# A change to a kernel

A Trainium2 kernel in Tile for eight cores. Each change is traced through the code before it is run; then its result is given, and at the end why.

## The inputs

From the reference program:

~~~python
kernel_name = 'mk_macaron_d1_jaxref_r8_930874'
~~~

The reference program's inputs, by name, type and shape, before any split over the cores:

~~~text
L0_attn_x: bfloat16 [32, 256, 128]
L0_attn_W_qkv: bfloat16 [128, 384]
L0_attn_W_out: bfloat16 [128, 128]
L0_ffn_router_w: bfloat16 [8, 128]
L0_ffn_w1: bfloat16 [128, 1536]
L0_ffn_w2: bfloat16 [1536, 128]
~~~

## The kernel

This version passes the check below.

~~~python
import numpy as np
import concourse.bass as bass
from concourse import mybir
F16 = mybir.dt.float16
BF = mybir.dt.bfloat16
F32 = mybir.dt.float32
ALU = mybir.AluOpType
AF = mybir.ActivationFunctionType
NB = 4
T = 256
WIDTHS = [128] * 4 + [256] * 4
CHUNK_EXPERT = [e for e in range(8) for _ in range(WIDTHS[e] // 128)]
NCH = len(CHUNK_EXPERT)
SUM_SCALE = 1.0 / T
H_SCALE = 0.5
Y_SCALE = 0.5 / H_SCALE ** 2
ORDER = """
    Y100 R10 H100 H101 H100 H101 xT H100 H102 xT H105 H102 H101 setup H105 R10 R10 H102 H103 setup R10 R10 H104 R10
    H103 R10 R10 R10 R10 H105 H104 R11 H103 H113 R10 H114 R10 H113 R11 H104 R10 W H114 W R10 R10 H112 R11 R10 R11 R10
    H110 H112 H114 W R11 W R10 R10 W H110 R10 R11 H125 R10 R11 R10 R11 H112 H132 H125 T1011 R11 T1000 H113 H132 T1010
    T1000 R11 H111 T1100 R11 H123 T1010 R11 H111 T1000 T1001 R11 H123 H110 H132 H111 T1010 R11 R11 T1011 T1001 H125
    H115 R11 H123 T1011 T1001 R11 T1100 H115 T1011 T1101 T1100 T1110 R11 H121 R11 F100 R11 T1110 H124 H121 H115 AT0
    Y110 T1100 R11 H124 AT0 T1110 AT0 H120 R11 H121 AT0 H124 H133 H120 AT0 AT0 H133 T1111 AT0 H122 T1211 T1111 H134
    H122 AT0 T1101 H120 H134 T1210 AT0 H130 T1101 T1200 H133 H135 AT0 H130 H122 T1101 AT0 H135 T1111 AT0 T1200 T1210
    F110 H131 H135 T1210 AT0 AT1 T1201 H130 H131 AT0 T1211 H134 AT1 T1301 AT0 AT0 AT1 Y120 T1201 T1200 AT1 T1210 H131
    AT0 AT1 AT1 T1211 T1201 AT1 AT0 AT0 T1211 AT0 T1311 AT0 AT1 T1300 F120 AT1 AT0 T1300 AT2 Y130 AT0 T1301 AT2 AT1
    AT0 T1300 AT1 T1301 AT1 AT2 T1311 AT0 AT2 AT1 T1310 AT2 T1311 AT0 AT1 T1310 AT2 W AT0 W AT1 AT1 H200 AT2 H203 H200
    R20 AT1 R20 AT2 T1310 H203 AT2 H200 H205 R20 AT1 H203 H205 H202 R20 AT1 AT1 T1301 H202 R20 H205 H201 R20 AT2 T1311
    AT1 R20 H201 H204 F130 R20 AT1 H204 H202 AT2 Y200 AT2 W W R20 AT2 W AT1 AT3 R20 W AT2 AT1 W H204 W R20 AT3 AT2 W W
    AT1 R20 R20 AT2 AT3 R20 AT1 R20 H201 AT3 W R20 R20 W AT1 R20 AT2 AT3 AT3 R20 H212 R20 AT3 H214 T2010 T2010 H212
    H214 R21 R21 AT3 T2010 AT2 T2000 H214 T2000 R21 H213 R21 AT3 R21 H215 R21 R21 R21 T2000 AT2 AT2 T2011 T2011 H215
    H213 T2000 T2011 AT3 T2010 H212 T2001 AT3 R21 AT3 AT2 H211 AT3 R21 AT2 T2001 H213 H211 H210 W R21 AT2 AT3 T2001
    H211 R21 R21 T2011 AT2 H215 R21 AT3 W AT3 W R21 W AT2 W W F200 R21 R21 H210 R21 AT2 AT3 F200 Y210 R21 AT2 AT3 H210
    R21 AT3 H225 AT3 R22 AT3 R22 H220 H225 T2110 T2100 R22 R22 R22 T2110 H220 R22 T2100 H224 H225 T2110 AT3 R22 R22
    H223 H220 R22 T2100 AT3 H224 T2110 R22 H223 T2101 T2101 R22 AT3 H222 H223 R22 R22 H221 T2101 AT3 H224 W W R22 H222
    H221 AT3 T2101 R22 AT3 T2111 H221 R22 R22 R22 H233 R22 R22 H232 T2111 H233 R23 H222 R23 T2210 H232 H231 H233 R23
    T2111 R23 T2210 H232 H231 H234 T2211 R23 H234 R23 H231 H235 F210 R23 T2201 T2211 R23 T2200 R23 Y220 H235 H230
    T2200 T2201 R23 F210 H230 H235 R23 H234 T2200 R23 R23 H230 T2210 T2201 R23 R23 T2310 R23 R23 T2311 T2310 T2201 R23
    T2311 T2211 R23 R23 T2300 T2310 F220 T2301 T2311 F220 T2300 Y231 T2310 T2301 T2311 T2300 W W T2301 W W F231 W Y230
    T2300 T2301 F230 F230 F231
""".split()
POOL_SQUARES = """
    H100 H102 H104 H105 H110 H114 H115 H122 H124 H125 H131 H135 H200 H201 H202 H204 H205 H210 H212 H213 H215 H221 H222
    H224 H225 H232 H235
""".split()
ACT_HALVES = """
    T1011 T1100 T1101 T1210 T1211 T1301 T1311 T2000 T2010 T2011 T2101 T2110 T2201
""".split()
DVE_COPIES = """
    AT0.6 AT0.8 AT1.6 AT2.26 AT2.6 AT2.8 AT3.20 F120.0 F231.0 H100.1 H101.1 H105.1 H114.1 H115.1 H120.1 H124.1 H201.1
    H214.1 H215.1 H222.1 H224.1
""".split()
def input_shard_spec():
    return {"L0_attn_x": (("core_a", "core_b", "hbm"), None, None)}
def _bf16(a):
    import ml_dtypes
    return np.asarray(a, np.float32).astype(ml_dtypes.bfloat16)
def _const_bf():
    ident = np.eye(128)
    center = np.eye(128) - 1.0 / 128
    ones = np.full((128, 2), 1.0 / 128)
    return _bf16(np.concatenate([ident, center, ones], 1))
def _const_f16():
    ident = np.eye(128, dtype=np.float32)
    inv = 1.0 / 500000.0 ** (np.arange(0, 8, 2, dtype=np.float32) / 8)
    t = 2 * np.arange(128)[:, None] + np.arange(2)[None, :]
    ang = t.astype(np.float32)[:, :, None] * inv[None, None, :]
    ang = np.tile(np.concatenate([ang, ang], -1), (1, 1, 16))
    cos, sin = np.cos(ang), np.sin(ang) * np.tile(np.repeat([-1.0, 1.0], 4), 16)
    sc = 8 ** -0.5
    cs = np.concatenate([cos * sc, cos, sin * sc, sin], -1).reshape(128, 1024)
    c = np.arange(128)
    blk = (c[:, None] // 8 == c[None, :] // 8) * SUM_SCALE
    return np.concatenate([ident, ident / Y_SCALE, cs, blk, blk], 1).astype(np.float16)
def kernel(tc, ins, outs):
    nc = tc.nc
    x, out = ins["L0_attn_x"], outs[0]
    with (
        tc.sbuf_pool(name="const", bufs=1) as cp,
        tc.sbuf_pool(name="work", bufs=1) as wp,
        tc.sbuf_pool(name="keep", bufs=1) as kp,
        tc.psum_pool(name="ph", bufs=2) as ph,
        tc.psum_pool(name="pt", bufs=2) as pt,
        tc.psum_pool(name="pm", bufs=1) as pm,
    ):
        nc.scalar.preload_act_table_set("natural_log_exp_and_others")
        w1 = cp.tile([128, 1536], BF, name="w1")
        nc.scalar.dma_start(out=w1[:, 0:512], in_=ins["L0_ffn_w1"][:, 0:512])
        nc.scalar.dma_start(out=w1[:, 512:1536], in_=ins["L0_ffn_w1"][:, 512:1536])
        cb = cp.tile([128, 258], BF, name="cb")
        nc.sync.dma_start(out=cb[:], in_=nc.inline_tensor(_const_bf(), name="ctab_bf")[:, :])
        identb, center, onesb = cb[:, 0:128], cb[:, 128:256], cb[:, 256:257]
        x_sb = kp.tile([128, NB, 2, 128], BF, name="x_sb")
        xv = x[:, :, :].rearrange("b (p n) d -> p b n d", n=2)
        nc.sync.dma_start(out=x_sb[:, 0:2], in_=xv[:, 0:2])
        rw = cp.tile([8, 128], BF, name="rw")
        nc.sync.dma_start(out=rw[:], in_=ins["L0_ffn_router_w"][:, :])
        const = cp.tile([128, 1536], F16, name="const")
        cdram = nc.inline_tensor(_const_f16(), name="ctab")
        nc.sync.dma_start(out=const[:, 0:256], in_=cdram[:, 0:256])
        nc.sync.dma_start(out=x_sb[:, 2:4], in_=xv[:, 2:4])
        ident, identy = const[:, 0:128], const[:, 128:256]
        cs = const[:, 256:1280].rearrange("p (n c) -> p n c", n=2)
        kvmask = const[:, 1280:1536]
        w2 = cp.tile([128, NCH, 128], BF, name="w2")
        nc.scalar.dma_start(out=w2[:], in_=ins["L0_ffn_w2"].rearrange("(c p) d -> p c d", p=128))
        wqkv = cp.tile([128, 384], BF, name="wqkv")
        nc.sync.dma_start(out=wqkv[:], in_=ins["L0_attn_W_qkv"][:, :])
        nc.sync.dma_start(out=const[:, 256:1536], in_=cdram[:, 256:1536])
        wout = cp.tile([128, 128], BF, name="wout")
        nc.sync.dma_start(out=wout[:], in_=ins["L0_attn_W_out"][:, :])
        eps = cp.tile([128, 1], F32, name="eps")
        nc.gpsimd.memset(eps[:], 1e-5)
        zero = cp.tile([128, 512], BF, name="zero")
        nc.vector.memset(zero[:], 0.0)
        warm = pt.tile([128, 512], F32, name="warm", tag="ye")
        for i in range(7):
            nc.tensor.matmul(warm[:], lhsT=zero[:, 0:128], rhs=zero[:], start=True, stop=True)
        xT0 = kp.tile([128, 2, 4, 128], F16, name="xT0")
        w1c = cp.tile([128, 1536], F16, name="w1c")
        def transpose_x(grp):
            tp = pm.tile([128, 4, 128], BF, name=f"tp{grp}", tag="m0")
            for n in range(4):
                nc.tensor.transpose(tp[:, n], x_sb[:, 2 * grp + n // 2, n % 2], identb)
            yield
            nc.vector.tensor_copy(xT0[:, grp], tp[:])
            yield
        def center_w1(k, eng):
            wps = ph.tile([128, 512], F32, name=f"wps{k}", tag="h") if k < 2 else pt.tile([128, 512], F32, name=f"wps{k}", tag="ye")
            nc.tensor.matmul(wps[:], lhsT=center, rhs=w1[:, k * 512:(k + 1) * 512], start=True, stop=True)
            dst = w1c[:, k * 512:(k + 1) * 512]
            if eng is nc.scalar:
                nc.scalar.activation(dst, wps[:], AF.Copy, scale=H_SCALE)
            else:
                eng.tensor_scalar(dst, wps[:], H_SCALE, None, ALU.mult)
        list(transpose_x(0))
        center_w1(0, nc.scalar)
        center_w1(1, nc.vector)
        center_w1(2, nc.scalar)
        def router_weights():
            rst = wp.tile([8, 6], F32, name="rst")
            rmv = wp.tile([8, 2], F32, name="rmv")
            nc.vector.bn_stats(rst[:], rw[:])
            nc.vector.bn_aggr(rmv[:], rst[:])
            rwc = wp.tile([8, 128], F32, name="rwc")
            nc.vector.tensor_scalar(rwc[:], rw[:], rmv[:, 0:1], None, ALU.subtract)
            rwh = wp.tile([8, 2, 128], F16, name="rwh")
            nc.vector.tensor_copy(rwh[:, 0], rwc[:])
            nc.vector.tensor_tensor(rwh[:, 1], rwc[:], rwh[:, 0], ALU.subtract)
            rwt_ps = pm.tile([128, 2, 8], F16, name="rwt_ps", tag="m0")
            for i in range(2):
                nc.tensor.transpose(rwt_ps[:, i], rwh[:, i], ident[0:8, 0:8])
            nc.vector.tensor_copy(rwt[:], rwt_ps[:])
        wall = cp.tile([128, 384], F16, name="wall")
        qkv = [kp.tile([128, 2, 512], F16, name=f"qkv{b}") for b in range(NB)]
        for b in range(NB):
            nc.gpsimd.memset(qkv[b][:, :, 384:512], 1.0)
        def setup_attn():
            wps = pm.tile([128, 384], F32, name="wqps", tag="m0")
            nc.tensor.matmul(wps[:], lhsT=center, rhs=wqkv[:], start=True, stop=True)
            yield
            nc.scalar.activation(wall[:], wps[:], AF.Copy)
            yield
        open_y = []
        def keep_warm():
            while True:
                if open_y:
                    nc.tensor.matmul(open_y[0], lhsT=zero[:, 0:128], rhs=zero[:, 0:open_y[0].shape[1] * 128], start=False, stop=False)
                yield
        def stream_tag(b):
            return f"m{b % 3}"
        def squares(xT, nt, xc, name):
            sq = wp.tile([128, nt, 128], BF, name=f"sq{name}")
            nc.scalar.activation(sq[:].rearrange("p n t -> p (n t)"), xc, AF.Square)
            return sq
        def stats(sq, nt, st, name):
            for i in range(nt):
                nc.tensor.matmul(st[:, i:i + 1], lhsT=sq[:, i], rhs=onesb, start=True, stop=True)
            yield
            lv = wp.tile([128, nt], F32, name=f"lv{name}")
            nc.scalar.activation(lv[:], st, AF.Ln, bias=eps[:])
            yield
            rs = wp.tile([128, nt], F32, name=f"rs{name}")
            nc.scalar.activation(rs[:], lv[:], AF.Exp, scale=-0.5)
            yield
            return lv, rs
        def router(xT, nt, c, name, tag=None):
            w = nt * 128
            if nt == 2:
                ps = pm.tile([128, w + 9 * nt], F32, name=f"xc{name}", tag=tag)
                xc, st, lg = ps[:, 0:w], ps[:, w:w + nt], ps[:, w + nt:]
            else:
                ps = pm.tile([128, w], F32, name=f"xc{name}", tag="m2")
                ps2 = pm.tile([128, 9 * nt], F32, name=f"lg{name}", tag="m1")
                xc, st, lg = ps[:], ps2[:, 0:nt], ps2[:, nt:]
            lg = lg.rearrange("p (n e) -> p n e", e=8)
            nc.tensor.matmul(xc, lhsT=center, rhs=xT.rearrange("p n t -> p (n t)"), start=True, stop=True)
            yield
            for i in range(nt):
                nc.tensor.matmul(lg[:, i], lhsT=xT[:, i], rhs=rwt[:, 0], start=True, stop=False)
                nc.tensor.matmul(lg[:, i], lhsT=xT[:, i], rhs=rwt[:, 1], start=False, stop=True)
            yield
            sq = squares(xT, nt, xc, name)
            yield
            z = wp.tile([128, nt, 16], F32, name=f"z{name}")
            nc.vector.tensor_copy(z[:, :, 0:8], lg)
            yield
            for i in range(nt):
                nc.vector.max(z[:, i, 8:16], z[:, i, 0:8])
                yield
            mask = wp.tile([128, nt, 8], F32, name=f"mask{name}")
            nc.vector.tensor_tensor(mask[:], z[:, :, 0:8], z[:, :, 9:10].to_broadcast([128, nt, 8]), ALU.is_ge)
            yield
            lv, rs = yield from stats(sq, nt, st, name)
            p = wp.tile([128, nt, 10], F32, name=f"p{name}")
            nc.vector.tensor_tensor(p[:], z[:, :, 0:10], rs[:, :, None].to_broadcast([128, nt, 10]), ALU.mult)
            yield
            nc.scalar.activation(p[:], p[:], AF.Exp, scale=-1.0)
            yield
            nc.scalar.activation(rs[:], lv[:], AF.Exp, scale=-1.0)
            yield
            nc.vector.tensor_scalar(p[:], p[:], 1e30, 1.0, ALU.min, ALU.add)
            yield
            nc.vector.reciprocal(p[:], p[:])
            yield
            den = wp.tile([128, nt], F32, name=f"den{name}")
            nc.vector.scalar_tensor_tensor(den[:], p[:, :, 8], 1e-20, p[:, :, 9], ALU.add, ALU.add)
            yield
            nc.vector.tensor_tensor(mask[:], p[:, :, 0:8], mask[:], ALU.mult)
            yield
            nc.vector.reciprocal(den[:], den[:])
            yield
            nc.vector.tensor_tensor(den[:], den[:], rs[:], ALU.mult)
            yield
            nc.vector.tensor_tensor(c, mask[:], den[:, :, None].to_broadcast([128, nt, 8]), ALU.mult)
            yield
        def hidden(xT, g, k, pool, tag):
            h = ph.tile([128, 2, T], F32, name=f"h{tag}{k}", tag="h")
            for i in range(2):
                c = 2 * k + i
                nc.tensor.matmul(h[:, i], lhsT=w1c[:, c * 128:(c + 1) * 128], rhs=xT.rearrange("p n t -> p (n t)"), start=True, stop=True)
            yield
            r = wp.tile([128, 2, T], F16, name=f"r{tag}{k}", tag=f"r_{tag}", bufs=4)
            if f"H{tag}{k}.1" in DVE_COPIES:
                nc.vector.tensor_scalar(r[:], h[:], 0.0, None, ALU.max)
            else:
                nc.scalar.activation(r[:], h[:], AF.Relu)
            yield
            eng = nc.gpsimd if pool else nc.vector
            eng.tensor_tensor(g[:, 2 * k:2 * k + 2], r[:], r[:], ALU.mult)
            yield
        def combine_half(y, g, c, t, half, final, by_act, late, ffn, tag):
            cc = c[:, t, half * 4:half * 4 + 4]
            diag = ident
            if by_act:
                dg = wp.tile([128, 4, 128], F16, name=f"dg{tag}{t}{half}", tag=f"dg{tag}{t}{half}")
                nc.gpsimd.tensor_tensor(dg[:], ident[:, None, :].to_broadcast([128, 4, 128]), cc[:, :, None].to_broadcast([128, 4, 128]), ALU.mult)
                yield
            ye = pt.tile([128, 4, 128], F32, name=f"ye{tag}{t}{half}", tag="ye")
            for k in ((0, 1, 2, 3) if half == 0 else range(4, NCH)):
                e = CHUNK_EXPERT[k]
                nc.tensor.matmul(ye[:, e % 4], lhsT=g[:, k, t * 128:(t + 1) * 128], rhs=w2[:, k],
                                 start=(k == 0 or CHUNK_EXPERT[k - 1] != e), stop=(k == NCH - 1 or CHUNK_EXPERT[k + 1] != e))
            yield
            pe = wp.tile([128, 4, 128], F16, name=f"pe{tag}{t}{half}", tag=f"pe_{tag}", bufs=4 if late else 3)
            if by_act or (late and half):
                nc.scalar.activation(pe[:], ye[:], AF.Copy)
            elif late:
                nc.vector.tensor_copy(pe[:], ye[:])
            else:
                nc.vector.tensor_tensor(pe[:], ye[:], cc[:, :, None].to_broadcast([128, 4, 128]), ALU.mult)
            yield
            if late:
                for e in range(4):
                    if half:
                        nc.scalar.activation(pe[:, e], pe[:, e], AF.Copy, scale=cc[:, e:e + 1])
                    else:
                        nc.vector.tensor_scalar(pe[:, e], pe[:, e], cc[:, e:e + 1], None, ALU.mult)
                yield
            for e in range(4):
                diag = dg[:, e] if by_act else ident
                lhsT, rhs = (pe[:, e], diag) if ffn == 1 else (diag, pe[:, e])
                nc.tensor.matmul(y[0][:, t], lhsT=lhsT, rhs=rhs, start=False, stop=(final and e == 3))
            if final:
                open_y.clear()
            yield
        def evacuate(task, step, dst, src, scale=None):
            if f"{task}.{step}" not in DVE_COPIES:
                nc.scalar.activation(dst, src, AF.Copy, scale=1.0 if scale is None else scale)
            elif scale is None:
                nc.vector.tensor_copy(dst, src)
            else:
                nc.vector.tensor_scalar(dst, src, scale, None, ALU.mult)
        def attn(xT, x2, name):
            tag = stream_tag(int(name))
            ps = pm.tile([128, 258], F32, name=f"xcb{name}", tag=tag)
            nc.tensor.matmul(ps[:, 0:256], lhsT=center, rhs=xT.rearrange("p n t -> p (n t)"), start=True, stop=True)
            yield
            sq = squares(xT, 2, ps[:, 0:256], f"b{name}")
            yield
            _, rs = yield from stats(sq, 2, ps[:, 256:258], f"b{name}")
            qv = qkv[int(name)]
            for n in range(2):
                qkps = pm.tile([128, 384], F32, name=f"qkps{name}{n}", tag=tag)
                nc.tensor.matmul(qkps[:], lhsT=xT[:, n], rhs=wall[:], start=True, stop=True)
                yield
                evacuate(f"AT{name}", 6 + 2 * n, qv[:, n, 0:384], qkps[:], rs[:, n:n + 1])
                yield
            qk = wp.tile([128, 2, 256], F16, name=f"qk{name}", tag=f"qk_{name}", bufs=1)
            rot = wp.tile([128, 2, 256], F16, name=f"rot{name}", tag=f"rot_{name}", bufs=1)
            nc.vector.tensor_tensor(qk[:], qv[:, :, 0:256], cs[:, :, 0:256], ALU.mult)
            yield
            src, sn, dst = (a.rearrange("p n (h s j) -> p n h s j", s=2, j=4) for a in (qv[:, :, 0:256], cs[:, :, 256:512], rot[:]))
            for i in range(2):
                nc.vector.tensor_tensor(dst[:, :, :, i], src[:, :, :, 1 - i], sn[:, :, :, i], ALU.mult)
                yield
            nc.vector.tensor_tensor(qk[:], qk[:], rot[:], ALU.add)
            yield
            ex = wp.tile([128, 2, 256], F16, name=f"ex{name}", tag=f"ex_{name}", bufs=1)
            nc.vector.tensor_scalar(ex[:], qk[:], 0.0, None, ALU.min)
            yield
            nc.vector.tensor_scalar(qk[:], qk[:], 0.0, None, ALU.max)
            yield
            nc.scalar.activation(ex[:], ex[:], AF.Exp)
            yield
            f = wp.tile([128, 2, 256], F16, name=f"f{name}", tag=f"f_{name}", bufs=1)
            nc.vector.tensor_tensor(f[:], qk[:], ex[:], ALU.add)
            yield
            kq = pm.tile([128, 512], F32, name=f"kq{name}", tag=tag)
            kv, qtp = kq[:, 0:256], kq[:, 256:512].rearrange("p (n t) -> p n t", n=2)
            for n in range(2):
                nc.tensor.matmul(kv, lhsT=f[:, n, 128:256], rhs=qv[:, n, 256:512], start=(n == 0), stop=(n == 1))
            yield
            for n in range(2):
                nc.tensor.matmul(qtp[:, n], lhsT=f[:, n, 0:128], rhs=ident, start=True, stop=True)
            yield
            kvm = wp.tile([128, 256], F16, name=f"kvm{name}", tag=f"kvm_{name}", bufs=1)
            nc.vector.tensor_tensor(kvm[:], kv, kvmask, ALU.mult)
            yield
            qt = wp.tile([128, 256], F16, name=f"qt{name}", tag=f"qt_{name}", bufs=1)
            evacuate(f"AT{name}", 20, qt[:], kq[:, 256:512])
            yield
            nd = pm.tile([128, 2, 256], F32, name=f"nd{name}", tag=tag)
            nc.tensor.matmul(nd[:, 1], lhsT=kvm[:, 128:256], rhs=qt[:], start=True, stop=True)
            nc.tensor.matmul(nd[:, 0], lhsT=kvm[:, 0:128], rhs=qt[:], start=True, stop=True)
            yield
            rec = wp.tile([128, 256], F32, name=f"rec{name}", tag=f"rec_{name}", bufs=1)
            nc.scalar.activation(rec[:], nd[:, 1], AF.Ln)
            yield
            nc.scalar.activation(rec[:], rec[:], AF.Exp, scale=-1.0)
            yield
            ot = wp.tile([128, 256], F16, name=f"ot{name}", tag=f"ot_{name}", bufs=1)
            nc.vector.scalar_tensor_tensor(ot[:], rec[:], 1e6 / SUM_SCALE, nd[:, 0], ALU.min, ALU.mult)
            yield
            ap = pm.tile([128, 2, 128], F32, name=f"ap{name}", tag=tag)
            nc.tensor.matmul(ap[:], lhsT=ident, rhs=xT, start=True, stop=False)
            nc.tensor.matmul(ap[:], lhsT=wout[:], rhs=ot[:], start=False, stop=True)
            yield
            evacuate(f"AT{name}", 26, x2, ap[:])
            yield
        def start1(y, xT, b):
            y.append(pt.tile([128, 2, 128], F32, name=f"ya{b}", tag="y", bufs=1))
            nc.tensor.matmul(y[0][:], lhsT=identy, rhs=xT, start=True, stop=False)
            open_y[:] = [y[0][:]]
            yield
        def end1(y, x1, b):
            evacuate(f"F1{b}0", 0, x1, y[0][:], Y_SCALE)
            yield
        PARTS = {b: ((0,), (1,)) if b == NB - 1 else ((0, 1),) for b in range(NB)}
        every = [kp.tile([128, 8, 2, 128], BF, name=f"every{b}") for b in range(NB)]
        recv = {}
        def start2(y, x2, b, part):
            y.append(pt.tile([128, 2, 128], F32, name=f"yc{b}{part[0]}", tag="y", bufs=1))
            for t in part:
                nc.tensor.matmul(y[0][:, t], lhsT=x2[:, t], rhs=identy, start=(t == part[0]), stop=False)
            open_y[:] = [y[0][:, part[0]:part[-1] + 1]]
            yield
        def end2(y, b, part, cc):
            n0, n = part[0], len(part)
            mine = kp.tile([128, n, 128], BF, name=f"mine{b}{n0}")
            evacuate(f"F2{b}{n0}", 0, mine[:], y[0][:, n0:n0 + n], Y_SCALE)
            yield
            dst = every[b][:, :, n0:n0 + n].rearrange("p r n d -> p r (n d)")
            cc.remote_dma_broadcast_einops(dst, mine[:].rearrange("p n d -> p (n d)"), remote_sem=recv[b, n0], repeat="R p f -> S p R f")
            cc.wait_inc(recv[b, n0], 16, acquire=[dst])
            if part == PARTS[b][-1]:
                nc.sync.dma_start(out=out.rearrange("(r b) (p n) d -> b p r n d", b=NB, n=2)[b], in_=every[b][:])
            yield
        def tiles(name):
            return [kp.tile([128, 2, 128], F16, name=f"{name}{b}") for b in range(NB)]
        x1, x2 = tiles("x1_"), tiles("x2_")
        g1 = [kp.tile([128, NCH, T], F16, name=f"g1_{b}") for b in range(NB)]
        g2 = g1
        c1 = [kp.tile([128, 4, 8], F16, name=f"c1_{g}") for g in range(2)]
        c2 = [kp.tile([128, 2, 8], F32 if b == 3 else F16, name=f"c2_{b}") for b in range(NB)]
        def x0(b):
            return xT0[:, b // 2, 2 * (b % 2):2 * (b % 2) + 2]
        rwt = cp.tile([128, 2, 8], F16, name="rwt")
        router_weights()
        tasks = {
            "xT": transpose_x(1), "setup": setup_attn(),
            "R10": router(xT0[:, 0], 4, c1[0][:], "a0"), "R11": router(xT0[:, 1], 4, c1[1][:], "a1"),
        }
        sends = [(b, p[0]) for b in range(NB) for p in PARTS[b]]
        engines = {mybir.EngineType.PE, mybir.EngineType.Pool, mybir.EngineType.Activation, mybir.EngineType.DVE}
        with (
            tc.collective(replica_groups=[list(range(8))], shared_outs=[e[:] for e in every], sems=len(sends)) as cc,
            tc.manual_schedule(engines=engines),
        ):
            recv.update(zip(sends, cc.sems))
            for b in range(NB):
                tasks[f"AT{b}"] = attn(x1[b][:], x2[b][:], f"{b}")
                tasks[f"R2{b}"] = router(x2[b][:], 2, c2[b][:], f"c{b}", stream_tag(b))
                for ffn, xT, g in ((1, x0(b), g1[b]), (2, x2[b][:], g2[b])):
                    for k in range(6):
                        t = f"H{ffn}{b}{k}"
                        tasks[t] = hidden(xT, g, k, t in POOL_SQUARES, f"{ffn}{b}")
                    c = c1[b // 2][:, 2 * (b % 2):2 * (b % 2) + 2] if ffn == 1 else c2[b][:]
                    for part in ((0, 1),) if ffn == 1 else PARTS[b]:
                        y, p = [], f"{ffn}{b}{part[0]}"
                        tasks["Y" + p] = start1(y, xT, b) if ffn == 1 else start2(y, xT, b, part)
                        tasks["F" + p] = end1(y, x1[b][:], b) if ffn == 1 else end2(y, b, part, cc)
                        for half in range(2):
                            for n in part:
                                t = f"T{ffn}{b}{n}{half}"
                                tasks[t] = combine_half(y, g, c, n, half, half == 1 and n == part[-1], t in ACT_HALVES,
                                                        ffn == 2 and b == NB - 1, ffn, f"{ffn}{b}")
            tasks["W"] = keep_warm()
            for t in ORDER:
                next(tasks[t])
~~~

## The check

Each version is built for the chip and then run in the instruction-level simulator with its race detector on. The run must end, and the outputs must be finite and agree with the reference within bounds. A version can fail by a data race, a semaphore race, a deadlock, NaN or inf, wrong values, a read of memory that it has not written, or a refusal by the build. The simulator fills memory that was never written with NaN and refuses most reads of bytes that still belong to an earlier tile. Tile gives a tile its slot at its first write; tiles of one tag take their slots in the order in which the code first writes them, while other ready work may be reordered; a deadlock over slots is found when the kernel is built. The race detector takes semaphore waits and drains, with what follows from them, as order. Queue order serves between TensorE's matmuls and transposes, except in the row-tile case below; on another engine it does not order a compute instruction's write after an earlier compute instruction's read, whatever the distance. It also counts as data races, when nothing orders them, two engines on one PSUM bank and 32-partition quadrant, reads included; two matmuls from different row tiles of one tiling mode into one bank and quadrant; and two Pool instructions in which different Q7 cores both read or both write the same 16 partitions, the cores being counted from each operand's start partition. A wait on an engine's compute instruction covers its earlier compute instructions. Most reads of SBUF or PSUM bytes last written under another tensor's name are refused, padding included.

## Change 1, to the kernel above

~~~diff
--- before.py
+++ after.py
@@ -15,40 +15,40 @@
 H_SCALE = 0.5
 Y_SCALE = 0.5 / H_SCALE ** 2
 ORDER = """
-    Y100 R10 H100 H101 H100 H101 xT H100 H102 xT H105 H102 H101 setup H105 R10 R10 H102 H103 setup R10 R10 H104 R10
-    H103 R10 R10 R10 R10 H105 H104 R11 H103 H113 R10 H114 R10 H113 R11 H104 R10 W H114 W R10 R10 H112 R11 R10 R11 R10
-    H110 H112 H114 W R11 W R10 R10 W H110 R10 R11 H125 R10 R11 R10 R11 H112 H132 H125 T1011 R11 T1000 H113 H132 T1010
-    T1000 R11 H111 T1100 R11 H123 T1010 R11 H111 T1000 T1001 R11 H123 H110 H132 H111 T1010 R11 R11 T1011 T1001 H125
-    H115 R11 H123 T1011 T1001 R11 T1100 H115 T1011 T1101 T1100 T1110 R11 H121 R11 F100 R11 T1110 H124 H121 H115 AT0
-    Y110 T1100 R11 H124 AT0 T1110 AT0 H120 R11 H121 AT0 H124 H133 H120 AT0 AT0 H133 T1111 AT0 H122 T1211 T1111 H134
-    H122 AT0 T1101 H120 H134 T1210 AT0 H130 T1101 T1200 H133 H135 AT0 H130 H122 T1101 AT0 H135 T1111 AT0 T1200 T1210
-    F110 H131 H135 T1210 AT0 AT1 T1201 H130 H131 AT0 T1211 H134 AT1 T1301 AT0 AT0 AT1 Y120 T1201 T1200 AT1 T1210 H131
-    AT0 AT1 AT1 T1211 T1201 AT1 AT0 AT0 T1211 AT0 T1311 AT0 AT1 T1300 F120 AT1 AT0 T1300 AT2 Y130 AT0 T1301 AT2 AT1
-    AT0 T1300 AT1 T1301 AT1 AT2 T1311 AT0 AT2 AT1 T1310 AT2 T1311 AT0 AT1 T1310 AT2 W AT0 W AT1 AT1 H200 AT2 H203 H200
-    R20 AT1 R20 AT2 T1310 H203 AT2 H200 H205 R20 AT1 H203 H205 H202 R20 AT1 AT1 T1301 H202 R20 H205 H201 R20 AT2 T1311
-    AT1 R20 H201 H204 F130 R20 AT1 H204 H202 AT2 Y200 AT2 W W R20 AT2 W AT1 AT3 R20 W AT2 AT1 W H204 W R20 AT3 AT2 W W
-    AT1 R20 R20 AT2 AT3 R20 AT1 R20 H201 AT3 W R20 R20 W AT1 R20 AT2 AT3 AT3 R20 H212 R20 AT3 H214 T2010 T2010 H212
-    H214 R21 R21 AT3 T2010 AT2 T2000 H214 T2000 R21 H213 R21 AT3 R21 H215 R21 R21 R21 T2000 AT2 AT2 T2011 T2011 H215
-    H213 T2000 T2011 AT3 T2010 H212 T2001 AT3 R21 AT3 AT2 H211 AT3 R21 AT2 T2001 H213 H211 H210 W R21 AT2 AT3 T2001
-    H211 R21 R21 T2011 AT2 H215 R21 AT3 W AT3 W R21 W AT2 W W F200 R21 R21 H210 R21 AT2 AT3 F200 Y210 R21 AT2 AT3 H210
-    R21 AT3 H225 AT3 R22 AT3 R22 H220 H225 T2110 T2100 R22 R22 R22 T2110 H220 R22 T2100 H224 H225 T2110 AT3 R22 R22
-    H223 H220 R22 T2100 AT3 H224 T2110 R22 H223 T2101 T2101 R22 AT3 H222 H223 R22 R22 H221 T2101 AT3 H224 W W R22 H222
-    H221 AT3 T2101 R22 AT3 T2111 H221 R22 R22 R22 H233 R22 R22 H232 T2111 H233 R23 H222 R23 T2210 H232 H231 H233 R23
-    T2111 R23 T2210 H232 H231 H234 T2211 R23 H234 R23 H231 H235 F210 R23 T2201 T2211 R23 T2200 R23 Y220 H235 H230
-    T2200 T2201 R23 F210 H230 H235 R23 H234 T2200 R23 R23 H230 T2210 T2201 R23 R23 T2310 R23 R23 T2311 T2310 T2201 R23
-    T2311 T2211 R23 R23 T2300 T2310 F220 T2301 T2311 F220 T2300 Y231 T2310 T2301 T2311 T2300 W W T2301 W W F231 W Y230
-    T2300 T2301 F230 F230 F231
+    Y100 R10 H101 H100 H101 H100 H103 setup H101 H103 H105 H100 W setup H105 H103 R10 R10 T1010 T1000 R10 R10 xT R10
+    R10 R10 H102 H105 R10 R10 xT H104 R10 H102 R11 R10 H104 R11 R10 H102 H113 R11 R11 H104 H112 R11 R10 R11 W R11 R10
+    R11 H113 R10 R11 R11 W R10 W R11 H112 H113 H114 R10 R10 R10 W R11 R10 H114 R10 H123 R11 T1000 R11 H112 R11 H110
+    H123 T1010 T1000 T1001 R11 H110 D1100 T1010 T1001 T1011 D1110 H115 R11 H110 T1001 T1011 H115 H111 W R11 R11 H111
+    R11 T1011 H114 H123 H132 R11 H115 F100 H125 H132 R11 H111 AT0 T1111 D1211 H125 AT0 T1100 H132 T1111 AT0 Y110 H121
+    AT0 T1100 H120 T1110 AT0 H125 H120 AT0 T1100 T1110 AT0 T1101 H121 H120 H124 D1210 T1101 AT0 T1110 H124 H121 H122
+    AT0 T1101 H122 T1111 H124 H134 AT0 D1200 F110 T1200 AT0 H134 H135 AT0 D1310 H122 AT1 T1200 T1210 AT0 H133 H134 AT1
+    H135 Y120 T1200 T1210 AT1 T1201 AT0 AT1 H133 D1300 AT1 AT1 T1211 AT0 AT0 T1201 H133 T1210 AT1 H130 AT0 H131 T1211
+    H135 AT1 AT0 H130 H131 AT0 T1201 AT1 AT0 T1211 H131 T1301 AT0 H130 F120 AT1 AT0 AT1 AT2 AT1 Y130 AT0 T1311 T1301
+    AT2 AT0 AT1 AT2 T1300 AT2 AT0 AT2 AT2 AT1 T1300 T1311 AT0 AT2 T1300 AT0 T1310 AT1 AT1 AT2 H203 AT2 H200 AT1 R20
+    H203 R20 AT2 AT1 H200 AT2 AT1 H203 H205 AT1 R20 R20 H204 H205 AT1 T1310 AT1 R20 H200 H205 H204 H202 R20 T1310 AT2
+    AT1 R20 R20 T1301 AT2 H202 H201 H204 AT2 T1311 R20 H201 AT2 W W F130 W W R20 AT1 H202 H201 Y200 AT2 AT3 R20 AT1
+    T2010 R20 R20 T2000 AT3 AT2 AT1 R20 AT3 R20 AT2 AT3 AT1 AT2 AT3 R20 AT3 R20 R20 H214 AT2 AT3 H212 R20 AT2 R21 H214
+    R21 R20 H212 AT3 AT2 D2010 T2010 H213 H212 T2000 D2000 H215 T2011 R21 R21 H215 D2001 H213 T2000 T2011 T2010 AT3
+    H214 T2001 AT2 H215 H211 R21 AT2 R21 AT3 H210 H213 T2001 R21 R21 W AT3 W AT2 R21 H211 T2001 AT3 T2011 R21 AT3 H210
+    T2101 R21 AT3 F200 H211 AT2 H210 R21 R21 T2111 AT3 AT3 R21 R21 Y210 AT2 W R21 R21 W R21 F200 AT3 H224 R21 R22 R22
+    R21 H225 H224 T2101 D2111 AT3 T2111 AT3 H220 AT3 H224 R22 T2100 R22 AT3 H225 T2110 T2100 H220 AT3 H225 H221 R22
+    R22 AT3 T2100 R22 H221 R22 H222 AT3 W T2110 W D2110 AT3 H223 R22 H221 H222 H220 AT3 T2110 R22 H223 AT3 T2101 R22
+    T2111 H222 H232 H223 R22 R22 F210 T2210 H232 R22 R23 R23 R22 Y220 H231 R23 R23 R22 R22 H232 H233 R22 R23 H231 R22
+    T2201 R23 R22 R23 T2210 H233 R23 H234 F210 R23 D2200 T2201 H230 H234 T2200 D2211 H231 R23 H230 H235 R23 H234 T2211
+    H233 T2200 H230 R23 H235 R23 T2200 T2310 R23 T2211 T2210 H235 T2201 R23 T2310 T2311 R23 T2211 R23 R23 T2311 T2300
+    R23 R23 W F220 T2310 T2301 T2311 F220 T2300 Y231 T2310 T2301 T2311 T2300 W W T2301 W W F231 W W Y230 T2300 T2301
+    F230 F230 F231
 """.split()
 POOL_SQUARES = """
-    H100 H102 H104 H105 H110 H114 H115 H122 H124 H125 H131 H135 H200 H201 H202 H204 H205 H210 H212 H213 H215 H221 H222
-    H224 H225 H232 H235
+    H103 H104 H105 H110 H112 H113 H121 H123 H125 H131 H132 H133 H134 H200 H202 H203 H204 H210 H213 H214 H220 H223 H224
+    H225 H232 H233
 """.split()
 ACT_HALVES = """
-    T1011 T1100 T1101 T1210 T1211 T1301 T1311 T2000 T2010 T2011 T2101 T2110 T2201
+    T1100 T1110 T1200 T1210 T1211 T1300 T1310 T2000 T2001 T2010 T2110 T2111 T2200 T2211
 """.split()
 DVE_COPIES = """
-    AT0.6 AT0.8 AT1.6 AT2.26 AT2.6 AT2.8 AT3.20 F120.0 F231.0 H100.1 H101.1 H105.1 H114.1 H115.1 H120.1 H124.1 H201.1
-    H214.1 H215.1 H222.1 H224.1
+    AT0.26 AT0.6 AT0.8 AT1.26 AT2.20 AT3.20 AT3.26 F130.0 F210.0 F231.0 H100.1 H101.1 H102.1 H105.1 H110.1 H125.1
+    H131.1 H133.1 H135.1 H205.1 H212.1 H215.1 H221.1 H235.1
 """.split()
 def input_shard_spec():
     return {"L0_attn_x": (("core_a", "core_b", "hbm"), None, None)}
@@ -249,13 +249,13 @@
             eng = nc.gpsimd if pool else nc.vector
             eng.tensor_tensor(g[:, 2 * k:2 * k + 2], r[:], r[:], ALU.mult)
             yield
-        def combine_half(y, g, c, t, half, final, by_act, late, ffn, tag):
+        def diagonals(c, t, half, dg, name):
+            dg.append(wp.tile([128, 4, 128], F16, name="dg" + name))
+            nc.gpsimd.affine_select(dg[0][:], c[:, t, half * 4:half * 4 + 4, None].to_broadcast([128, 4, 128]),
+                                    [[0, 4], [1, 128]], ALU.is_equal, nothing, base=0, channel_multiplier=-1)
+            yield
+        def combine_half(y, g, c, t, half, final, dg, late, ffn, tag):
             cc = c[:, t, half * 4:half * 4 + 4]
-            diag = ident
-            if by_act:
-                dg = wp.tile([128, 4, 128], F16, name=f"dg{tag}{t}{half}", tag=f"dg{tag}{t}{half}")
-                nc.gpsimd.tensor_tensor(dg[:], ident[:, None, :].to_broadcast([128, 4, 128]), cc[:, :, None].to_broadcast([128, 4, 128]), ALU.mult)
-                yield
             ye = pt.tile([128, 4, 128], F32, name=f"ye{tag}{t}{half}", tag="ye")
             for k in ((0, 1, 2, 3) if half == 0 else range(4, NCH)):
                 e = CHUNK_EXPERT[k]
@@ -263,7 +263,7 @@
                                  start=(k == 0 or CHUNK_EXPERT[k - 1] != e), stop=(k == NCH - 1 or CHUNK_EXPERT[k + 1] != e))
             yield
             pe = wp.tile([128, 4, 128], F16, name=f"pe{tag}{t}{half}", tag=f"pe_{tag}", bufs=4 if late else 3)
-            if by_act or (late and half):
+            if dg is not None or (late and half):
                 nc.scalar.activation(pe[:], ye[:], AF.Copy)
             elif late:
                 nc.vector.tensor_copy(pe[:], ye[:])
@@ -278,7 +278,7 @@
                         nc.vector.tensor_scalar(pe[:, e], pe[:, e], cc[:, e:e + 1], None, ALU.mult)
                 yield
             for e in range(4):
-                diag = dg[:, e] if by_act else ident
+                diag = dg[0][:, e] if dg is not None else ident
                 lhsT, rhs = (pe[:, e], diag) if ffn == 1 else (diag, pe[:, e])
                 nc.tensor.matmul(y[0][:, t], lhsT=lhsT, rhs=rhs, start=False, stop=(final and e == 3))
             if final:
@@ -395,6 +395,8 @@
         c2 = [kp.tile([128, 2, 8], F32 if b == 3 else F16, name=f"c2_{b}") for b in range(NB)]
         def x0(b):
             return xT0[:, b // 2, 2 * (b % 2):2 * (b % 2) + 2]
+        diags = {}
+        nothing = nc.gpsimd.to_reg(0.0)
         rwt = cp.tile([128, 2, 8], F16, name="rwt")
         router_weights()
         tasks = {
@@ -423,7 +425,10 @@
                         for half in range(2):
                             for n in part:
                                 t = f"T{ffn}{b}{n}{half}"
-                                tasks[t] = combine_half(y, g, c, n, half, half == 1 and n == part[-1], t in ACT_HALVES,
+                                if t in ACT_HALVES:
+                                    diags[t] = []
+                                    tasks["D" + t[1:]] = diagonals(c, n, half, diags[t], t)
+                                tasks[t] = combine_half(y, g, c, n, half, half == 1 and n == part[-1], diags.get(t),
                                                         ffn == 2 and b == NB - 1, ffn, f"{ffn}{b}")
             tasks["W"] = keep_warm()
             for t in ORDER:
~~~

### Trace

1. Hunks in order.
 - `ORDER` is rewritten. It touches the tags `ye` (2 banks), `h` (2), `y` (1), `m0`, `m1` and `m2` (1 each), and the SBUF tags `pe_*` and `r_*`.
 - `POOL_SQUARES`, `ACT_HALVES` and `DVE_COPIES` move work between engines.
 - `diagonals` is a new task. It writes `dg` [128,4,128] F16 with `affine_select` on Pool, in place of the multiply in `combine_half`.
 - `combine_half` takes a list `dg` and loses one step for ACT halves.
 - `diags` and `nothing = nc.gpsimd.to_reg(0.0)` are new names.
 - The task loop registers `D...` tasks.

2. The new instruction. The pattern `[[0, 4], [1, 128]]` with `base=0, channel_multiplier=-1` gives j − p for element (e, j) on partition p. `is_equal` keeps the input where j = p and fills elsewhere with the register holding 0.0. The input is `c[:, t, half*4:half*4+4, None]` broadcast over 128, so `dg[p,e,p] = c[p,t,4*half+e]`. That is the same matrix that `ident` times `cc` gave, and it involves no multiplication. Input and output are SBUF, F16 and start at partition 0, so Pool touches no PSUM and each core keeps its own 16 partitions.

3. Is each `dg` written before it is read, and under its own name? `ACT_HALVES` has 14 names, and `ORDER` has D1100, D1110, D1211, D1210, D1200, D1310, D1300, D2010, D2000, D2001, D2111, D2110, D2200 and D2211: 14, each once. Each comes before the third step of its T, for example `D2000 H215 T2011` ahead of the third T2000, and `D2110` ahead of the third T2110. `dg[0]` therefore exists when `diag = dg[0][:, e]` runs. The names `"dg" + t` are unique, and the space grows by one 1 KiB tile.

4. Is `c` ready for each D? R10 with nt=4 has 22 steps, and its 22nd stands just before `H123 R11 T1000`. D1100 and D1110 follow it. R11 reaches 22 at `H132 R11 H111 AT0 T1111 D1211`, just ahead of D1211. R2b has 20 steps. The 20th R20 is `R21 R20 H212 AT3 AT2 D2010`, the 20th R21 precedes `H225 H224 T2101 D2111`, and the 20th R22 precedes the second T2210. Block 3 has an F32 `c2` but no ACT half with `ffn` 2, so no D reads it.

5. Step counts. AT0 runs 27 times, ending at `T1300 AT0 T1310`. AT1 reaches 27 before the first H214, and AT3 reaches 27 just before `T2111 H222 H232`. T1100 now has three steps and appears three times. No generator counted here runs past its end or stops short.

6. The single-slot tags. R11's second step writes `lga1` on `m1`, which needs `lga0` to be finished. R10's 11th step (the Ln, the last reader) stands before the first R11, so it closes. AT3's first tile on `m0` needs R20's PSUM to be done at step 9; R20 has run 10 steps at `Y200 AT2 AT3`. AT0's 27 steps precede the first R20, and AT3's precede the first R23. On `m0`, `wqps` is read by the second `setup` before `xT` allocates `tp1`.

7. `y` (one slot). F100 precedes Y110, F110 precedes Y120, F120 precedes Y130, F130 precedes Y200, the first F200 precedes Y210, the first F210 precedes Y220, the first F220 precedes Y231, and F231 precedes Y230. Halves that start before their Y, such as T1111 and T2101, use `y[0]` only in their last step, after the Y.

8. Is the half marked final the last one? T1011's third step follows T1001's. T1111's third follows T1101's. T1211, T1311, T2011 and T2111 also come last in their blocks. T2211 needs care: in the stretch `T2310 R23 T2211 T2210 H235 T2201 R23` the T2211 is its second step, since the `D2211` before it is another task. Its third comes after T2201's third. W adds zero-valued products with `start=False` to an open tile only, and stops once `open_y` is cleared.

9. `ye` (two slots). T1010 and T1000 open; both are evacuated before T1001. T1200 and T1210 are evacuated before T1201 and T1211 respectively. T1301 is evacuated before T1300, then T1300 and T1311 before T1310. T2101 and T2111 are evacuated before T2100 and T2110. T2200 is evacuated before T2310 allocates, and T2211 before T2311. No third live tile appears. For `h`, the early trips (H101, H100, H103, H105) and a middle run (H113, H112, H114, H123, H110, H115) also keep at most two between steps 1 and 2.

10. `pe_11` has three slots and four tiles: T1111, T1100, T1110, T1101. T1111's tile is written first and read last, after T1101's. When T1101 writes, T1100's tile has been read, so three are live. In `pe_13` and `pe_21` too, the tile written first is read after the one written fourth. Could that deadlock? Allocation that takes a free slot finds T1100's; strict rotation would wait on T1111 and close a cycle. Tile allocates from a pool of free slots, so a slot is available. Still, the passing order does not seem to exercise this.

11. Data inputs. T1010 and T1000 at their early place need chunks 0–3, written by H100 and H101, both at three steps by then. T1001 needs H102–H105, all complete. T2201 needs H222–H225, complete. `g2 = g1`: H20x rewrites `g1[0]` long after T10xx read it. H12x and R11 start after the second `xT`.

12. Engine moves. Squares move between Pool and DVE with SBUF F16 operands only. Copies out of PSUM go to DVE or ACT, both of which the Trainium skill's PSUM page allows to read it; Pool receives none. The ACT halves read `ye` with a Copy as before. Cross-engine order on banks comes from Tile's tracking.

13. `nothing` is set on Pool before any D, and the closure reads it only when a D runs. The Trainium skill does not say whether a register is accepted as the fill. No printed line speaks against it.

14. Weighing: data, counts, PSUM slots and the final flags all close. The riskiest new access is the `affine_select` write with its register fill, closed by the D-before-T placement in `ORDER` and by j − p = 0 picking the diagonal. The residual risk is the `pe_*` slot order, which would be a build-time deadlock. The forecast is a pass.

Verdict before the run: it passes the check (chance of passing: 77 in 100).

### Result

The version passed the check.

## Why change 1 passed

A near version deadlocked:

~~~text
concourse.bass_interp.DeadlockException: Deadlock detected!
Tile dg14_409 (needed by I-410, InstTensorScalarAffineSelect from kernel.py::254) is waiting for a slot of tag 'dg14' (without tag= or offset=, a tile's tag is its name) of pool 'work' (bufs=1); all of that tag's slots are held by dg14_392.
If the tiles on a line above must be live at the same time, raise bufs= for their tag or give some of them another tag.
Core 0, ins I-415, InstTensorTensor from kernel.py::250 deadlocked waiting for instruction I-410, InstTensorScalarAffineSelect from kernel.py::254 to start in instruction I-415
[cut]
~~~

From that version to this one:

~~~diff
--- before.py
+++ after.py
@@ -250,6 +250,6 @@
             eng.tensor_tensor(g[:, 2 * k:2 * k + 2], r[:], r[:], ALU.mult)
             yield
-        def diagonals(c, t, half, dg):
-            dg.append(wp.tile([128, 4, 128], F16, name=f"dg{len(diags)}"))
+        def diagonals(c, t, half, dg, name):
+            dg.append(wp.tile([128, 4, 128], F16, name="dg" + name))
             nc.gpsimd.affine_select(dg[0][:], c[:, t, half * 4:half * 4 + 4, None].to_broadcast([128, 4, 128]),
                                     [[0, 4], [1, 128]], ALU.is_equal, nothing, base=0, channel_multiplier=-1)
@@ -428,5 +428,5 @@
                                 if t in ACT_HALVES:
                                     diags[t] = []
-                                    tasks["D" + t[1:]] = diagonals(c, n, half, diags[t])
+                                    tasks["D" + t[1:]] = diagonals(c, n, half, diags[t], t)
                                 tasks[t] = combine_half(y, g, c, n, half, half == 1 and n == part[-1], diags.get(t),
                                                         ffn == 2 and b == NB - 1, ffn, f"{ffn}{b}")
~~~

The place most easily broken is the life of the diagonal tiles. `diagonals` is a generator, so its first line runs at the first `next(tasks[t])`, after the loops have filled `diags` with all 14 names. In the near version `f"dg{len(diags)}"` therefore gave every D the name `dg14`. The message states the rule: a tile without `tag=` or `offset=` has its name as tag, here with `bufs=1`. So 14 tiles shared one slot.

`ORDER` runs D1100, then D1110, before any T1100. I-410 waits for the slot that `dg14_392` holds; likely these are D1110's and D1100's tiles. That slot frees only after T1100's last matmuls. T1100 reads `g[:, k]` for chunks 0 to 3, and chunks 0 and 1 come from H110. H110 is in `POOL_SQUARES`, and its third step stands after D1110, so Pool reaches the square only after the blocked `affine_select`. I-415, the `InstTensorTensor` waiting for I-410, is likely that square. The cycle closes at build, so nothing reaches a chip.

Here `name="dg" + name`, with `t` passed as an argument at creation, gives each ACT half its own tag and slot. In the kernel before the change, `tag=f"dg{tag}{t}{half}"` did the same.

The trace in hindsight. Step 3 decided the case: it checked that each D comes before its T's third step and that the names `"dg" + t` are unique, which is what keeps 14 slots apart. It did not ask when the name is evaluated. Recounted: 14 D tasks; R10 has 22 steps, R20 has 20 and AT0 has 27, each matching its occurrences in `ORDER`.

The result settles two open doubts: the register fill in step 13, which was a guess, and the `pe_*` slots in step 10. There T1111's tile outlives T1100's among three slots, and the build accepted it.

To carry over. When tile allocation moves into a Python generator, an expression in its body ahead of the first `yield`, such as the name here, takes its value at the first `next`; only the arguments are fixed at creation. If the name is also the tag, check that tiles live together get different ones.
